# A change to a kernel

A Trainium2 kernel in raw Bass. Each change is traced through the code before it is run; then its result is given, and at the end why.

## The inputs

From the reference program:

~~~python
kernel_name = 'mk_decoder_preln_d4_seqx_r8_e7a077'
~~~

The reference program's inputs, by name, type and shape:

~~~text
x: float32 [8, 256, 128]
ctx_1024: float32 [8, 256, 128]
mask_Bx1xSxS2_ff0: float32 [8, 1, 256, 256]
L0_attn_w_attn: float32 [384, 128]
L0_attn_b_attn: float32 [384]
L0_attn_la_attn: float32 [32, 128]
L0_attn_lb_attn: float32 [384, 32]
L0_attn_w_proj: float32 [128, 128]
L0_attn_b_proj: float32 [128]
L0_attn_la_proj: float32 [32, 128]
L0_attn_lb_proj: float32 [128, 32]
L0_xattn_Wq: float32 [128, 128]
L0_xattn_bq: float32 [128]
L0_xattn_Wk: float32 [128, 128]
L0_xattn_bk: float32 [128]
L0_xattn_Wv: float32 [128, 128]
L0_xattn_bv: float32 [128]
L0_xattn_Wo: float32 [128, 128]
L0_xattn_bo: float32 [128]
L0_ffn_w_gate: int32 [384, 128]
L0_ffn_w_up: int32 [384, 128]
L0_ffn_w_down: int32 [128, 384]
L1_attn_Wq: float32 [128, 128]
L1_attn_Wk: float32 [128, 128]
L1_attn_Wv: float32 [128, 128]
L1_attn_Wo: float32 [128, 128]
L1_xattn_Wgq: float32 [64, 128]
L1_xattn_bgq: float32 [64]
L1_xattn_Wgk: float32 [64, 128]
L1_xattn_bgk: float32 [64]
L1_xattn_w_gate: float32 []
L1_xattn_b_gate: float32 []
L1_xattn_Wh: float32 [128, 128]
L1_xattn_bh: float32 [128]
L1_ffn_gate_w: float32 [8, 128]
L1_ffn_w1: float32 [8, 128, 512]
L1_ffn_w2: float32 [8, 512, 128]
L2_attn_Wq: float32 [128, 128]
L2_attn_Wk: float32 [128, 128]
L2_attn_Wv: float32 [128, 128]
L2_attn_Wo: float32 [128, 128]
L2_xattn_Wq: float32 [128, 128]
L2_xattn_Wk: float32 [128, 128]
L2_xattn_Wv: float32 [128, 128]
L2_ffn_gate_w: float32 [16, 128]
L2_ffn_w1: float32 [16, 128, 256]
L2_ffn_w2: float32 [16, 256, 128]
L3_xattn_wo_w: float32 [128, 128]
L3_xattn_wo_b: float32 [128]
L3_ffn_router_w: float32 [8, 128]
L3_ffn_expert_gate: float32 [8, 128, 256]
L3_ffn_expert_up: float32 [8, 128, 256]
L3_ffn_expert_down: float32 [8, 256, 128]
L3_ffn_shared_gate: float32 [128, 256]
L3_ffn_shared_up: float32 [128, 256]
L3_ffn_shared_down: float32 [256, 128]
~~~

## The kernel

This version passes the check below. Parts that the changes do not touch are left out, as marked.

~~~python
from contextlib import ExitStack
from dataclasses import dataclass
import numpy as np
import concourse.bass as bass
from concourse import mybir
F32 = mybir.dt.float32
BF16 = mybir.dt.bfloat16
I32 = mybir.dt.int32
U32 = mybir.dt.uint32
ALU = mybir.AluOpType
ACT = mybir.ActivationFunctionType
AX = mybir.AxisListType
P = 128
B, S, D = 8, 256, 128
TPB = S // P
NT = B * TPB
H, HD = 16, 8
VW = HD + 1
BIG = -1.0e30
# ... lines 20 to 25 stand in the diff
        self.sem, self.n = sem, n
    def credit(self, eng):
# ... lines 28 to 37 left out
    def step(self, ins):
        ins.then_inc(self.count.sem, 1)
        self.k += 1
        self.eng.wait_ge(self.count.sem, self.count.now(self.b, self.k))
# ... lines 42 to 57 left out
        def sb(name, shape, dt=F32):
            return ctx.enter_context(nc.sbuf_tensor(name, shape, dt))
# ... lines 60 to 68 left out
        self.ident = sb("ident", [P, P])
# ... lines 70 to 75 left out
def layernorm_scales(nc, mem, name, sem):
    with nc.Block() as block:
        @block.scalar
        def _(act):
# ... lines 80 to 82 left out
            nc.scalar.activation(mem.rstd[:], mem.lnv[:], ACT.Exp, scale=-0.5).then_inc(sem, 1)
# ... lines 84 to 111 left out
def load_and_turn(nc, mem, w, dram):
    with ExitStack() as ctx:
        sems = ctx.enter_context(Semaphores(nc))
        def sb(name, shape, dt=F32):
            return ctx.enter_context(nc.sbuf_tensor(name, shape, dt))
        def sem(name):
            return sems(name)
# ... lines 119 to 135 left out
        first, casts = sem("x_loaded"), sem("dequantized")
# ... lines 137 to 140 left out
        lane, kind = sb("lane", [P, P], I32), sb("lane_kind", [P, 3, P], I32)
        slot = sb("lane_slot", [P, 2, P])
# ... lines 143 to 190 left out
        with nc.Block() as block:
            @block.sync
            def _(sp):
                sp.dma_start(mem.x[:], dram["x"].rearrange("b (t p) d -> p (b t) d", p=P)).then_inc(first, 16)
                for dst, src in lora_loads:
                    sp.dma_start(dst, src).then_inc(s_lora, 16)
                for dst, src in ctx_loads:
                    sp.dma_start(dst, src).then_inc(s_ctx, 16)
                for dst, src in rest:
                    sp.dma_start(dst, src).then_inc(s_rest, 16)
            @block.gpsimd
            def _(pool):
                steps = Chain(pool, Count(built, 0))
                nc.gpsimd.iota(lane[:], pattern=[[0, P]], base=0, channel_multiplier=1).then_inc(lanes, 1)
                for dst in (mem.ident, mem.identb):
                    steps.step(nc.gpsimd.memset(dst[:], 0.0))
                    steps.step(nc.gpsimd.affine_select(out=dst[:], in_=dst[:], compare_op=ALU.not_equal, fill=1.0,
                                                       base=0, pattern=[[-1, P]], channel_multiplier=1))
                steps.step(nc.gpsimd.iota(w["offset"][:], pattern=[[1, P]], base=P, channel_multiplier=-1))
                steps.step(nc.gpsimd.iota(w["desc_int"][:], pattern=[[-1, 16]], base=16, channel_multiplier=0))
# ... lines 211 to 216 stand in the diff
                                                   fill=BIG, base=0, pattern=[[-1, P]], channel_multiplier=1))
                steps.step(nc.gpsimd.memset(w["strict"][:], 0.0))
                steps.step(nc.gpsimd.affine_select(out=w["strict"][:], in_=w["strict"][:], compare_op=ALU.is_gt,
                                                   fill=BIG, base=0, pattern=[[1, P]], channel_multiplier=-1))
# ... lines 221 to 227 left out
                steps.step(nc.gpsimd.affine_select(out=tri[half:P, 1, 3 * half:S], in_=tri[half:P, 1, 3 * half:S],
                                                   compare_op=ALU.is_ge, fill=BIG, base=0, pattern=[[-1, half]],
                                                   channel_multiplier=1))
                for dst in (w["sel"][:],):
                    steps.step(nc.gpsimd.memset(dst, 0.0))
                    for off in (0, 32):
                        steps.step(nc.gpsimd.affine_select(out=dst, in_=dst, compare_op=ALU.not_equal, fill=1.0,
                                                           base=-off, pattern=[[-1, H], [0, P]], channel_multiplier=1))
                steps.step(nc.gpsimd.memset(w["rows"][:], 1.0))
                steps.step(nc.gpsimd.affine_select(out=w["rows"][:], in_=w["rows"][:], compare_op=ALU.is_ge, fill=0.0, base=0,
                                                   pattern=[[-HD, H]], channel_multiplier=1))
                steps.step(nc.gpsimd.affine_select(out=w["rows"][:], in_=w["rows"][:], compare_op=ALU.is_ge, fill=0.0,
                                                   base=HD - 1, pattern=[[HD, H]], channel_multiplier=-1))
# ... lines 241 to 253 left out
                for a in range(2):
                    for r in range(2):
                        at = w["place"][:, a, :].rearrange("p (j r e) -> p j r e", j=4, r=2)[:, :, r, 0:HD]
                        steps.step(nc.gpsimd.affine_select(out=at, in_=at, compare_op=ALU.not_equal, fill=1.0, base=-64 * a - 32 * r,
                                                           pattern=[[-HD, 4], [-1, HD]], channel_multiplier=1))
                steps.step(nc.gpsimd.memset(w["spread"][:], 0.0))
                at = w["spread"][:].rearrange("p (i e) -> p i e", e=16)
                steps.step(nc.gpsimd.affine_select(out=at, in_=at, compare_op=ALU.not_equal, fill=1.0, base=-HD,
                                                   pattern=[[-16, 8], [0, 16]], channel_multiplier=1))
                w["built"] = steps.k
            @block.tensor
            def _(pe):
                pe.wait_ge(built, 4)
                pe.wait_ge(s_lora, 16 * len(lora_loads))
                for i, (src, dst) in enumerate(turns):
# ... lines 269 to 280 left out
                    nc.tensor.transpose(psum[i % rings][0:src.shape[1], 0:r], src, mem.ident[0:r, 0:r]).then_inc(turned, 1)
            @block.scalar
            def _(act):
                for dst, src in square_loads:
                    act.dma_start(dst, src).then_inc(s_square, 16)
                for dst, src in rest_act:
                    act.dma_start(dst, src).then_inc(s_rest, 16)
                for i, (src, dst) in enumerate(turns):
                    if not by_dve[i]:
                        act.wait_ge(turned, i + 1)
                        nc.scalar.copy(dst, psum[i % rings][0:src.shape[1], 0:src.shape[0]]).then_inc(moved_act, 1)
            @block.vector
            def _(dve):
# ... lines 294 to 299 left out
                steps.step(nc.vector.tensor_tensor(slot[:, 1, :], slot[:, 0, :], kind[:, 1, :], ALU.add))
                nc.vector.tensor_scalar(w["low4"][:], kind[:, 2, 0:1], 4.0, None, ALU.is_equal)
                for j in range(4):
                    nc.vector.tensor_scalar(w["rows4"][:, j:j + 1], kind[:, 0, 0:1], 8.0 * j, None, ALU.is_equal)
                    last = nc.vector.tensor_scalar(w["sel4"][:, j, :], slot[:, 1, :], float(j), None, ALU.is_equal)
                steps.step(last)
                dve.wait_ge(first, 16)
                for t in range(NT):
                    steps.step(nc.vector.bn_stats(mem.stats[:, t % 2, :], mem.x[:, t, :]))
                    steps.step(nc.vector.bn_aggr(mem.mv[:, t, :], mem.stats[:, t % 2, :]))
                dve.wait_ge(built, w["iotas"])
# ... lines 311 to 316 stand in the diff
                steps.step(nc.vector.tensor_scalar(w["offset"][:], w["offset"][:], 3, None, ALU.bitwise_and))
                steps.step(nc.vector.tensor_scalar(w["same"][:], w["offset"][:], 0.0, BIG, ALU.is_gt, ALU.mult))
                dve.wait_ge(s_ctx, 16 * len(ctx_loads))
                for j in range(3):
                    nc.vector.tensor_scalar(ffn_nat[:, j, :], ffn_int[:, j, :], float(np.float32(1.0 / 127.0)), None,
                                            ALU.mult).then_inc(casts, 1)
                for i, (src, dst) in enumerate(turns):
                    if by_dve[i]:
                        dve.wait_ge(turned, i + 1)
                        nc.vector.tensor_copy(dst, psum[i % rings][0:src.shape[1], 0:src.shape[0]]).then_inc(moved_dve, 1)
# ... lines 327 to 338 left out
def first_experts(w, dram):
    return [
# ... lines 341 to 346 stand in the diff
            (w["L2_ffn_w2"], dram["L2_ffn_w2"].rearrange("e (c f) d -> f e c d", f=P)),
            (w["L3_ffn_gate"][:, 0:8, :], dram["L3_ffn_expert_gate"].rearrange("e d f -> d e f")),
# ... lines 349 to 356 left out
class Hidden:
    near: object
    cross: object
# ... lines 360 to 366 stand in the diff
    SCORE_AT = ((0, 0), (2, 0), (2, 1), (2, 2), (0, 1), (0, 2))
    rope = wq_rot is not None
    biased = bo is not None
    with ExitStack() as ctx:
        sems = ctx.enter_context(Semaphores(nc))
        def sb(n, shape, dt=F32):
            return ctx.enter_context(nc.sbuf_tensor(f"{name}_{n}", shape, dt))
        def ps(n):
            return ctx.enter_context(nc.psum_tensor(f"{name}_{n}", [P, 512], F32))
        def sem(n):
            return sems(f"{name}_{n}")
        h = sb("h", [P, TPB, D])
        hT = sb("hT", [P, 2, S])
# ... lines 380 to 404 left out
        s_yT, s_out, s_x = sem("yT_ready"), sem("out_done"), sem("x_done")
        s_rq, s_rk = sem("q_roped"), sem("k_roped")
        chain = sem("dve_chain")
        w["late_count"] += 16 * len(loads)
        with nc.Block() as block:
            if loads:
                @block.sync
# ... lines 412 to 419 stand in the diff
                nc.gpsimd.memset(mx[:], 0.0).then_inc(consts, 1)
                pool.wait_ge(consts, 2)
# ... lines 422 to 424 left out
                def variants(src, dst, b, done):
                    for j in range(4):
                        last = nc.gpsimd.tensor_scalar(dst[:, b % 3, j, :], src[:, b % 3, :], w["rows4"][:, j:j + 1], None, ALU.mult)
                    last.then_inc(done, 1)
                for b in range(B):
# ... lines 430 to 446 left out
                    if biased:
# ... lines 448 to 450 left out
                        nc.gpsimd.tensor_tensor(at, at, out_bias[:].unsqueeze(1).to_broadcast([P, TPB, D]), ALU.add).then_inc(s_biased, 1)
            @block.tensor
            def _(pe):
# ... lines 454 to 472 left out
                def queries(b):
                    pe.wait_ge(s_hT, b + 1)
                    nc.tensor.matmul(psM[:, 0:S], wq, hT[:, b % 2, :], start=True, stop=True)
                    if rope:
                        nc.tensor.matmul(psM[:, S:2 * S], wq_rot, hT[:, b % 2, :], start=True, stop=True).then_inc(s_q, 1)
                    else:
                        nc.tensor.matmul(psM[:, S:2 * S], wk, source(b), start=True, stop=True).then_inc(s_q, 1)
                def keys(b):
                    pe.wait_ge(s_rq, b + 1)
                    nc.tensor.matmul(psM[:, 0:S], wk, hT[:, b % 2, :], start=True, stop=True)
                    nc.tensor.matmul(psM[:, S:2 * S], wk_rot, hT[:, b % 2, :], start=True, stop=True).then_inc(s_k, 1)
                def values(b):
# ... lines 485 to 489 left out
                    src = source(b)
# ... lines 491 to 529 left out
                def logits(b, n, a):
# ... lines 531 to 748 left out
            def _(dve):
# ... lines 750 to 778 left out
                def reduce(m):
                    b, p = divmod(m, SLOTS)
                    r0, k = SCORE_AT[p]
                    for a in range(2):
                        r = r0 + a
                        dve.wait_ge(s_score, 2 * m + a + 1)
                        if k == 0:
                            if b >= 1:
                                dve.wait_ge(s_mxt, b)
                            dst = mx[:, 0, r, 0:4]
                        else:
                            dst = part[:, k - 1, r, :]
                        nc.vector.tensor_reduce(dst, psS[a][:].rearrange("p (j n) -> p j n", j=4), AX.X, ALU.max).then_inc(s_red, 1)
                def first_reduce(k, r):
                    dve.wait_ge(s_score, 4 * k + r + 1)
                    dst = mx[:, 0, r, 0:4] if k == 0 else part[:, k - 1, r, :]
# ... lines 795 to 866 left out
        def sb(n, shape, dt=F32):
            return ctx.enter_context(nc.sbuf_tensor(f"{name}_{n}", shape, dt))
        def ps(n):
            return ctx.enter_context(nc.psum_tensor(f"{name}_{n}", [P, 512], F32))
        def sem(n):
            return sems(f"{name}_{n}")
# ... lines 873 to 898 left out
        s_yT, s_out, s_x = sem("yT_ready"), sem("out_done"), sem("x_done")
# ... lines 900 to 1255 left out
        def sb(n, shape, dt=F32):
            return ctx.enter_context(nc.sbuf_tensor(f"{name}_{n}", shape, dt))
        def ps(n):
            return ctx.enter_context(nc.psum_tensor(f"{name}_{n}", [P, 512], F32))
        def sem(n):
            return sems(f"{name}_{n}")
        h = sb("h", [P, TPB, D])
        hT = sb("hT", [P, 2, S])
# ... lines 1264 to 1280 left out
        s_raw, s_den, s_rest, s_yT, s_out, s_x = (sem("raw_ready"), sem("sums_spread"), sem("rest_ready"), sem("yT_ready"),
                                                  sem("out_done"), sem("x_done"))
# ... lines 1283 to 1626 left out
def lone_head(nc, mem, w, name, kind):
    gnosis, causal, dilated = kind == "gnosis", kind == "causal", kind == "dilated"
    KEYS = (P, S) if causal else (S, S)
    SC = float(D) ** -0.5 * (0.5 if gnosis else 1.0)
    HB, TB = 4, 3
    with ExitStack() as ctx:
        sems = ctx.enter_context(Semaphores(nc))
        def sb(n, shape, dt=F32):
            return ctx.enter_context(nc.sbuf_tensor(f"{name}_{n}", shape, dt))
        def ps(n):
            return ctx.enter_context(nc.psum_tensor(f"{name}_{n}", [P, 512], F32))
        def sem(n):
            return sems(f"{name}_{n}")
        h, hT = sb("h", [P, HB, TPB, D]), sb("hT", [P, TB, S])
# ... lines 1641 to 1651 left out
        s_mid, s_h, s_turn, s_hT = sem("centred"), sem("h_ready"), sem("h_turned"), sem("hT_ready")
# ... lines 1653 to 1657 left out
        s_y, s_yt, s_yT, s_out, s_x = sem("y_ready"), sem("y_turned"), sem("yT_ready"), sem("out_done"), sem("x_done")
        s_bn, s_bias, s_bias_kept, s_biased = sem("stats_chain"), sem("bias_spread"), sem("bias_kept"), sem("x_biased")
# ... lines 1660 to 1964 left out
def normalize_and_turn(nc, mem, w, name, hT, h_all=None, router=None):
    with ExitStack() as ctx:
        sems = ctx.enter_context(Semaphores(nc))
        def sb(n, shape, dt=F32):
            return ctx.enter_context(nc.sbuf_tensor(f"{name}_{n}", shape, dt))
# ... lines 1970 to 1973 left out
        psR = ctx.enter_context(nc.psum_tensor(f"{name}_psR", [P, 512], F32))
# ... lines 1975 to 1979 left out
        with nc.Block() as block:
# ... lines 1981 to 2005 left out
            def _(pe):
# ... lines 2007 to 2015 left out
                def batch(b, final):
                    if not final:
                        turn(b + 1)
                    if router:
                        gate, n, logits = router
# ... lines 2021 to 2041 left out
def experts(nc, mem, w, name, members, func, gates=None, stats=True):
# ... lines 2043 to 2048 left out
    with ExitStack() as ctx:
        sems = ctx.enter_context(Semaphores(nc))
        def sb(n, shape, dt=F32):
            return ctx.enter_context(nc.sbuf_tensor(f"{name}_{n}", shape, dt))
# ... lines 2053 to 2058 left out
        psG, psU, psY = ps("psG"), ps("psU") if glu else None, ps("psY")
# ... lines 2060 to 2066 left out
        with nc.Block() as block:
            @block.tensor
            def _(pe):
# ... lines 2070 to 2081 left out
                with pe.Fori(0, B) as b:
                    for u, (j, g) in enumerate(units):
                        source, w1, wup, _, _ = members[j]
# ... lines 2085 to 2097 left out
            def _(act):
                s_act.credit(act)
                act.preload_act_table(func)
                with act.Fori(0, B) as b:
                    for u, (j, g) in enumerate(units):
                        n = len(g)
                        act.wait_ge(s_up.sem, s_up.now(b, u + 1))
                        if glu:
                            act.wait_ge(s_hid.sem, s_hid.now(b, back(u, U) + 1))
                            dst = act_out[:, u % 2, 0:n, :]
                        else:
                            act.wait_ge(s_down.sem, s_down.now(b, back(j, J) + 1))
                            dst = hid[:, j % 2, g[0]:g[0] + n, :]
# ... lines 2111 to 2151 left out
def turn_and_route(nc, mem, w, name, gate, n, logits, hT=None, h_all=None):
    CHUNK = 4
    CHUNKS = NT // CHUNK
    with ExitStack() as ctx:
        sems = ctx.enter_context(Semaphores(nc))
        def sb(name_, shape, dt=F32):
            return ctx.enter_context(nc.sbuf_tensor(f"{name}_{name_}", shape, dt))
        def ps(name_):
            return ctx.enter_context(nc.psum_tensor(f"{name}_{name_}", [P, 512], F32))
        def sem(name_):
            return sems(f"{name}_{name_}")
        if h_all is None:
            h_all = sb("h", [P, NT, D])
        if hT is None:
            hT = sb("hT", [P, NT * P])
# ... lines 2167 to 2207 left out
def choose_by_expert(nc, mem, w, name, logits, place, place_rows, gate_rows, E, keep):
    with ExitStack() as ctx:
        sems = ctx.enter_context(Semaphores(nc))
        def sb(n, shape, dt=F32):
            return ctx.enter_context(nc.sbuf_tensor(f"{name}_{n}", shape, dt))
        def sem(n):
            return sems(f"{name}_{n}")
        R = B * E
        mx, total = sb("mx", [P, NT, 1]), sb("total", [P, NT, 1])
        ex, ready = sb("exp", [P, NT, E]), sb("probs", [P, TPB, B, E])
        rows, left = sb("rows", [R, S]), [sb(f"left{i}", [R, S]) for i in range(2)]
        best, mark, marked = sb("best", [R, 8]), sb("mark", [R, S]), sb("marked", [P, TPB, R])
        psR = ctx.enter_context(nc.psum_tensor(f"{name}_psR", [P, 512], F32))
# ... lines 2221 to 2272 left out
def chosen_experts(nc, mem, w, name, h_all, place, place_rows, gate_rows, w1, w2, spread_at, E, keep):
    CHUNKS, PAIRS = w1.shape[2] // P, B // 2
    R = B * E
    with ExitStack() as ctx:
        sems = ctx.enter_context(Semaphores(nc))
        def sb(n, shape, dt=F32):
            return ctx.enter_context(nc.sbuf_tensor(f"{name}_{n}", shape, dt))
        def ps(n):
            return ctx.enter_context(nc.psum_tensor(f"{name}_{n}", [P, 512], F32))
        def sem(n):
            return sems(f"{name}_{n}")
# ... lines 2284 to 2287 left out
        psU, psY, psB, psX = ([ps(f"{n}{i}") for i in range(2)] for n in ("psU", "psY", "psB", "psX"))
        s_pick, s_in, s_inner = sem("picked"), sem("gathered"), sem("inner_ready")
        s_up, s_hid, s_down, s_y = sem("up_done"), sem("hidden_ready"), sem("down_done"), sem("y_ready")
        s_wide, s_gate, s_put, s_out, s_x, s_bn = sem("widened"), sem("gates_wide"), sem("put_ready"), sem("out_done"), sem("x_done"), sem("stats_done")
        with nc.Block() as block:
# ... lines 2293 to 2331 left out
            def _(pe):
# ... lines 2333 to 2351 left out
                def up(e, c):
# ... lines 2353 to 2355 left out
                    nc.tensor.matmul(psU[u % 2][:], w1[:, e, c * P:(c + 1) * P], inner[:, e, :], start=True, stop=True).then_inc(s_up, 1)
                def down(e):
                    pe.wait_ge(s_hid, (e + 1) * CHUNKS)
                    if e >= 2:
                        pe.wait_ge(s_y, e - 1)
# ... lines 2361 to 2365 left out
                def scatter(c):
                    pe.wait_ge(s_put, (c + 1) * E)
                    if c >= 1:
                        pe.wait_ge(s_x, 2 * c)
# ... lines 2370 to 2388 left out
                pe.wait_ge(s_y, E)
# ... lines 2390 to 2392 left out
            def _(act):
                act.preload_act_table(ACT.Gelu)
                def keep_y(e):
                    act.wait_ge(s_down, e + 1)
                    nc.scalar.copy(inner[:, e, :], psY[e % 2][:]).then_inc(s_y, 1)
                def keep_gates(i):
# ... lines 2399 to 2401 left out
                    nc.scalar.copy(wide[:, i % 2, :], psB[i % 2][:, S:2 * S]).then_inc(s_gate, 1)
                for b in range(B):
                    act.wait_ge(s_in, b + 1)
                    nc.scalar.copy(inner[:, :, b * keep:(b + 1) * keep], psX[b % 2][:].rearrange("p (e k) -> p e k", e=E)).then_inc(s_inner, 1)
# ... lines 2406 to 2416 left out
def first_best(nc, steps, w, probs, best, equal, key, onehot, n):
    wide = [P, NT, n]
    steps.step(nc.vector.tensor_reduce(best, probs, AX.X, ALU.max))
    steps.step(nc.vector.tensor_tensor(equal, probs, best.to_broadcast(wide), ALU.is_equal))
    desc = w["desc"][:, 0:n].unsqueeze(1).to_broadcast(wide)
# ... lines 2422 to 2428 stand in the diff
            return ctx.enter_context(nc.sbuf_tensor(f"{name}_{n}", shape, dt))
        def sem(n):
            return sems(f"{name}_{n}")
# ... lines 2432 to 2434 left out
        val, key = [sb(f"val{i}", [P, NT, 1]) for i in range(2)], [sb(f"key{i}", [P, NT, 1]) for i in range(2)]
        total, rank, at, fits = (sb(n, [P, NT, 1]) for n in ("total", "rank", "at", "fits"))
        ahead = sb("ahead", [P, NT, E])
        psR = ctx.enter_context(nc.psum_tensor(f"{name}_psR", [P, 2, NT, E], F32))
        chain, e_done, ranked, counted = sem("chain"), sem("exp_done"), sem("ranked"), sem("counted")
        with nc.Block() as block:
            @block.scalar
# ... lines 2442 to 2447 stand in the diff
                nc.tensor.matmul(psR[:, 0, :, :], w["earlier"][:], count[:], start=True, stop=True)
                nc.tensor.matmul(psR[:, 1, :, :], w["ones"][:], count[:], start=True, stop=True).then_inc(ranked, 1)
            @block.vector
            def _(dve):
# ... lines 2452 to 2455 left out
                first_best(nc, steps, w, probs[:], val[0][:], equal[:], key[0][:], one[0][:], E)
                steps.step(nc.vector.scalar_tensor_tensor(rest[:], one[0][:], -2.0, probs[:], ALU.mult, ALU.add))
                first_best(nc, steps, w, rest[:], val[1][:], equal[:], key[1][:], one[1][:], E)
                nc.vector.tensor_tensor(count[:], one[0][:], one[1][:], ALU.add).then_inc(counted, 1)
                steps.step(nc.vector.tensor_tensor(total[:], val[0][:], val[1][:], ALU.add))
                steps.step(nc.vector.tensor_scalar(total[:], total[:], 1e-6, None, ALU.add))
# ... lines 2462 to 2467 stand in the diff
                    steps.step(nc.vector.tensor_tensor(ahead[:, t, :], ahead[:, t - 1, :], psR[:, 1, t - 1, :], ALU.add))
                steps.step(nc.vector.tensor_tensor(ahead[:], ahead[:], psR[:, 0, :, :], ALU.add))
                for i in range(2):
# ... lines 2471 to 2485 stand in the diff
    with ExitStack() as ctx:
        sems = ctx.enter_context(Semaphores(nc))
        def sb(n, shape, dt=F32):
            return ctx.enter_context(nc.sbuf_tensor(f"{name}_{n}", shape, dt))
        def ps(n):
# ... lines 2491 to 2535 stand in the diff
                    pe.wait_ge(s_load[c % 3], 16 * (c // 3 + 1))
# ... lines 2537 to 2543 stand in the diff
                    for k in range(UNITS):
# ... lines 2545 to 2548 left out
                        nc.tensor.matmul(psU[u % 3][:, 0:capacity], w1[:, 2 * c + j, f * P:(f + 1) * P],
                                         xT[:, c % 2, j * capacity:(j + 1) * capacity], start=True, stop=True).then_inc(s_up, 1)
                def down(c):
                    pe.wait_ge(s_hid, UNITS * (c + 1))
                    if c >= 1:
                        pe.wait_ge(s_y, c)
                    at = 0
                    for t in range(TILES):
# ... lines 2557 to 2565 left out
                        first = t * P - j * capacity
# ... lines 2567 to 2581 left out
            def _(act):
                act.preload_act_table(ACT.Gelu)
                for c in range(PAIRS):
                    for k in range(UNITS):
# ... lines 2586 to 2589 left out
                        nc.scalar.activation(hid[:, c % 2, k, :], psU[u % 3][:, 0:capacity], ACT.Gelu).then_inc(s_hid, 1)
            @block.vector
            def _(dve):
                def keep_rows(c):
# ... lines 2594 to 2616 stand in the diff
                        last = nc.vector.bn_stats(mem.stats[:, t, :], mem.x[:, b * TPB + t, :])
                    last.then_inc(s_bn, 1)
                    dve.wait_ge(s_bn, 2 * b + 1)
                    for t in range(TPB):
                        last = nc.vector.bn_aggr(mem.mv[:, b * TPB + t, :], mem.stats[:, t, :])
                    last.then_inc(s_bn, 1)
                    dve.wait_ge(s_bn, 2 * b + 2)
                keep_rows(0)
                for c in range(PAIRS + 1):
                    if c + 1 < PAIRS:
# ... lines 2627 to 2632 left out
def one_expert(nc, mem, w, name, hT, h_all, logits, packed, unpacked, out, E):
    CHUNK = 4
    CHUNKS = NT // CHUNK
    WIDE = CHUNK * P
    TILES = NT + E - 1
    GROUPS = (TILES + CHUNK - 1) // CHUNK
# ... lines 2639 to 2645 left out
    with ExitStack() as ctx:
        sems = ctx.enter_context(Semaphores(nc))
        def sb(n, shape, dt=F32):
            return ctx.enter_context(nc.sbuf_tensor(f"{name}_{n}", shape, dt))
        def ps(n):
            return ctx.enter_context(nc.psum_tensor(f"{name}_{n}", [P, 512], F32))
        def sem(n):
            return sems(f"{name}_{n}")
# ... lines 2654 to 2656 left out
        before = [sb(f"ahead{i}", [P, 8 + NT, E]) for i in range(2)]
        ends = [sb(f"ends{i}", [P, 1, 4 + E]) for i in range(2)]
        used = sb("used", [P, 1, E], I32)
        slot = sb("slot", [P, NT], U32)
        past, expert, offset = sb("past", [P, TILES, E]), sb("expert", [P, TILES, 1]), sb("expert_offset", [P, TILES], I32)
        act_out, hid = sb("act_out", [P, 2, WIDE]), sb("hidden", [P, 2, PARTS, WIDE])
        xe, xT, y = sb("rows", [P, TILES, D]), sb("rowsT", [P, 2, WIDE]), sb("y", [P, TILES, D])
        back_rows = sb("back_rows", [P, NT, D])
        mine = sb("weights", [P, RING, ONE])
        common = every[:, E * ONE:(E + 1) * ONE]
        psG, psU, psY = ([ps(f"{n}{i}") for i in range(2)] for n in ("psG", "psU", "psY"))
        psR, psX = ps("psR"), ps("psX")
        chain, e_done, s_one, s_ranked = sem("chain"), sem("exp_done"), sem("chosen"), sem("ranked")
        s_scaled, s_slot, s_offset, s_scatter = sem("rows_scaled"), sem("slots_ready"), sem("offsets_ready"), sem("scattered")
        s_load, s_store = [sem(f"rows_loaded{j}") for j in range(GROUPS)], sem("y_stored")
        s_up, s_act, s_hid, s_down, s_add = (sem(n) for n in ("up_done", "act_ready", "hidden_ready", "down_done", "shared_added"))
        s_turned, s_xT, s_back, s_x, s_out = (sem(n) for n in ("rows_turned", "rowsT_ready", "rows_back", "x_done", "stored"))
        s_tup, s_tact, s_thid, s_tdown, s_y = (sem(n) for n in ("tile_up", "tile_act", "tile_hidden", "tile_down", "y_ready"))
        s_mine = sem("weights_copied")
        backs = [s_back] + [sem(f"rows_back{c}") for c in range(1, CHUNKS)]
        def group(j):
            return range(CHUNK * j, min(CHUNK * (j + 1), TILES))
        def rows_of(buffer, j):
            g = group(j)
            return buffer[P * g[0]:P * (g[-1] + 1), :].rearrange("(t p) d -> p t d", p=P)
        def down_group(i):
            return i // CHUNK
        with nc.Block() as block:
            @block.gpsimd
            def _(pool):
                pool.wait_ge(s_slot, 1)
                for t in range(NT):
                    if t % CHUNK == 0:
                        pool.wait_ge(s_scaled, t // CHUNK + 1)
                    nc.gpsimd.indirect_dma_start(packed, bass.IndirectOffsetOnAxis(ap=slot[:, t:t + 1], axis=0),
                                                 h_all[:, t, :], None).then_inc(s_scatter, 16)
                pool.wait_ge(s_offset, 1)
                for i in range(TILES):
# ... lines 2695 to 2697 left out
                    nc.gpsimd.tensor_copy(mine[:, i % RING, :], every[:, bass.ds(at, ONE)]).then_inc(s_mine, 1)
                pool.wait_ge(s_store, 16 * GROUPS)
                for t in range(NT):
                    nc.gpsimd.indirect_dma_start(back_rows[:, t, :], None, unpacked,
                                                 bass.IndirectOffsetOnAxis(ap=slot[:, t:t + 1], axis=0)).then_inc(backs[t // CHUNK], 16)
            @block.sync
            def _(sp):
                sp.wait_ge(s_scatter, 16 * NT)
                for j in range(GROUPS):
                    sp.dma_start(xe[:, group(j)[0]:group(j)[-1] + 1, :], rows_of(packed, j)).then_inc(s_load[j], 16)
                for j in range(GROUPS):
                    sp.wait_ge(s_y, j + 1)
                    sp.dma_start(rows_of(unpacked, j), y[:, group(j)[0]:group(j)[-1] + 1, :]).then_inc(s_store, 16)
                final = out.rearrange("b (t p) d -> p (b t) d", p=P)
                for c in range(CHUNKS):
                    sp.wait_ge(s_x, c + 1)
# ... lines 2714 to 2810 left out
            def _(dve):
# ... lines 2812 to 2824 left out
                def keep_rows(j):
# ... lines 2826 to 2829 left out
                    nc.vector.tensor_copy(xT[:, j % 2, 0:n], psX[:, 0:n]).then_inc(s_xT, 1)
# ... lines 2831 to 2864 left out
                nc.vector.tensor_copy(slot[:], rank[:, :, 0]).then_inc(s_slot, 1)
# ... lines 2866 to 2872 left out
                nc.vector.tensor_scalar(offset[:], expert[:, :, 0], float(E - 1), float(ONE), ALU.min, ALU.mult).then_inc(s_offset, 1)
# ... lines 2874 to 2883 left out
                for c in range(CHUNKS):
# ... lines 2885 to 2887 left out
                    nc.vector.tensor_tensor(mem.x[:, at, :], mem.x[:, at, :], back_rows[:, at, :], ALU.add).then_inc(s_x, 1)
def decoder(nc, dram, out):
    with ExitStack() as ctx:
        def sb(name, shape, dt=F32):
            return ctx.enter_context(nc.sbuf_tensor(name, shape, dt))
        mem = Mem(nc, ctx)
# ... lines 2894 to 2915 left out
        w["offset"] = sb("offset", [P, P], I32)
        w["sel"], w["nm"] = sb("sel", [P, H, P], BF16), sb("neg_max", [P, S], BF16)
        w["rows"] = sb("head_rows", [P, H])
# ... lines 2919 to 2921 left out
        w["neg_tri"], w["neg_ones"], w["ones"], w["earlier"] = (sb(n, [P, P]) for n in ("neg_tri", "neg_ones", "ones", "earlier"))
        w["count"], w["count_int"] = sb("count_from_one", [P, GN]), sb("count_int", [P, GN], I32)
# ... lines 2924 to 2931 stand in the diff
        at, tb = w["causal"][:], w["trinity"]
        causal = Hidden(at, None, at, (at, None, at))
        trinity = Hidden(tb[:, 0, 0:P], tb[:, 1, 0:P], tb[:, 1, P:S], (tb[:, 0, 0:P], tb[:, 1, 0:P], tb[:, 1, P:S]))
        qk = float(HD) ** -0.5
# ... lines 2936 to 2943 stand in the diff
            normalize_and_turn(nc, mem, w, "L0n", hT)
            experts(nc, mem, w, "L0f", [(hT, w["L0_ffn_w_gate"][:], w["L0_ffn_w_up"][:], w["L0_ffn_w_down"][:], None)], ACT.Silu)
        stick_heads(nc, mem, w, "L1a", wq=w["L1_attn_Wq"][:], wk=w["L1_attn_Wk"][:], wv=w["L1_attn_Wv"][:],
                    wo=w["L1_attn_Wo"][:], probs_at=w["scores"][:, 0:2 * 2 * 3 * 512], scale=qk)
        lone_head(nc, mem, w, "L1x", "gnosis")
        keep = int(2.0 * S / 8)
        with nc.sbuf_tensor("h1", [P, NT, D], F32) as h_all, nc.sbuf_tensor("logits1", [P, NT, 8], F32) as logits, \
                nc.sbuf_tensor("place1", [P, TPB, B * 8], F32) as place, nc.sbuf_tensor("place_rows1", [B * 8, S], BF16) as place_rows, \
                nc.sbuf_tensor("gate_rows1", [B * 8, S], F32) as gate_rows:
            turn_and_route(nc, mem, w, "L1n", w["L1_ffn_gate_w"][:], 8, logits, h_all=h_all)
            choose_by_expert(nc, mem, w, "L1r", logits, place, place_rows, gate_rows, 8, keep)
            chosen_experts(nc, mem, w, "L1f", h_all, place, place_rows, gate_rows, w["L1_ffn_w1"], w["L1_ffn_w2"],
                           w["scores"][:, 0:(B // 2) * 8 * S], 8, keep)
        quad_heads(nc, mem, w, "L2a", wq=w["L2_attn_Wq"][:], wq_rot=w["L2_attn_Wq_rot"][:], wk=w["L2_attn_Wk"][:],
# ... lines 2958 to 2975 stand in the diff
        "L0_ffn_w_up", "L0_ffn_w_down", "L1_attn_Wq", "L1_attn_Wk", "L1_attn_Wv", "L1_attn_Wo", "L1_xattn_Wgq",
        "L1_xattn_bgq", "L1_xattn_Wgk", "L1_xattn_bgk", "L1_xattn_w_gate", "L1_xattn_b_gate", "L1_xattn_Wh",
        "L1_xattn_bh", "L1_ffn_gate_w", "L1_ffn_w1", "L1_ffn_w2", "L2_attn_Wq", "L2_attn_Wk", "L2_attn_Wv", "L2_attn_Wo",
        "L2_xattn_Wq", "L2_xattn_Wk", "L2_xattn_Wv", "L2_ffn_gate_w", "L2_ffn_w1", "L2_ffn_w2", "L3_xattn_wo_w",
# ... lines 2980 to 3003 left out
~~~

## The check

Each version is built for the chip and then run in the instruction-level simulator with its race detector on. The run must end, and the outputs must be finite and agree with the reference within bounds. A version can fail by a data race, a semaphore race, a deadlock, NaN or inf, wrong values, a read of memory that it has not written, or a refusal by the build. The simulator fills memory that was never written with NaN and refuses most reads of bytes that still belong to an earlier tile.

## Change 1, to the kernel above

~~~diff
--- before.py
+++ after.py
@@ -20,6 +20,8 @@
 LEAST = -3.0e38
 SLOTS2 = 16 * 320
 ROWS2 = SLOTS2 + 2 * B * S
+ROW2 = P + 2
+TILES3 = B * S // P + 7
 EPS = 1e-5
 class Count:
     def __init__(self, sem, n):
@@ -211,6 +213,7 @@
                 steps.step(nc.gpsimd.iota(w["count_int"][:], pattern=[[1, GN]], base=1, channel_multiplier=0))
                 steps.step(nc.gpsimd.iota(w["token_int"][:], pattern=[[B * S, 2], [P, NT]], base=0, channel_multiplier=1))
                 steps.step(nc.gpsimd.iota(w["tile_int"][:], pattern=[[P, NT + 7]], base=0, channel_multiplier=0))
+                steps.step(nc.gpsimd.iota(w["blank_int"][:], pattern=[[P, SLOTS2 // P]], base=2 * B * S, channel_multiplier=1))
                 w["iotas"] = steps.k
                 steps.step(nc.gpsimd.memset(w["causal"][:], 0.0))
                 steps.step(nc.gpsimd.affine_select(out=w["causal"][:], in_=w["causal"][:], compare_op=ALU.is_ge,
@@ -311,6 +314,8 @@
                 steps.step(nc.vector.tensor_copy(w["desc"][:], w["desc_int"][:]))
                 steps.step(nc.vector.tensor_copy(w["count"][:], w["count_int"][:]))
                 steps.step(nc.vector.tensor_copy(w["token"][:], w["token_int"][:]))
+                steps.step(nc.vector.memset(w["blank"][:], 0.0))
+                steps.step(nc.vector.tensor_copy(w["blank"][:, :, 0], w["blank_int"][:]))
                 steps.step(nc.vector.tensor_copy(w["tile_at"][:], w["tile_int"][:]))
                 steps.step(nc.vector.tensor_scalar(w["slot_int"][:], lane[:, 0:1], GN - 1, None, ALU.bitwise_and))
                 steps.step(nc.vector.tensor_scalar(w["slot_col"][:], w["slot_int"][:], 1.0, None, ALU.add))
@@ -341,6 +346,17 @@
         (w["L1_ffn_w1"], dram["L1_ffn_w1"].rearrange("e d f -> d e f")),
         (w["L1_ffn_w2"], dram["L1_ffn_w2"].rearrange("e (c f) d -> f e c d", f=P)),
     ]
+def blanks(w):
+    def rows(buffer, n, a, b):
+        return buffer[0:n, a:b].rearrange("(a p) d -> p a d", p=P)
+    def zeros(n):
+        return w["zeros"][:].unsqueeze(1).to_broadcast([P, n // P, D])
+    return [
+        (rows(w["packed"], SLOTS2, 0, D), zeros(SLOTS2)),
+        (rows(w["packed"], SLOTS2, D, ROW2), w["blank"][:]),
+        (rows(w["unpacked"], 2 * B * S, 0, D), zeros(2 * B * S)),
+        (rows(w["sorted"], TILES3 * P, 0, D), zeros(TILES3 * P)),
+    ]
 def last_experts(w, dram):
     return [
             (w["L2_ffn_w1"], dram["L2_ffn_w1"].rearrange("e d f -> d e f")),
@@ -360,7 +376,7 @@
     far: object
     scores: tuple
 def quad_heads(nc, mem, w, name, *, wq, wk, wv, wo, wq_rot=None, wk_rot=None, bq=None, bk=None, bv=None, bo=None,
-               cross=False, mask, scale, loads=(), clear=None):
+               cross=False, mask, scale, loads=(), clear=()):
     KINDS = ((0, 0), (1, 0), (1, 1))
     SLOTS, ITEMS, SLOT = 6, 12, 32
     RING = 3
@@ -412,8 +428,8 @@
                 def _(sp):
                     for dst, src in loads:
                         sp.dma_start(dst, src).then_inc(w["late"], 16)
-                    if clear:
-                        sp.dma_start(clear[0], clear[1]).then_inc(clear[2], 16)
+                    for dst, src in clear:
+                        sp.dma_start(dst, src).then_inc(w["zeroed"], 16)
             @block.gpsimd
             def _(pool):
                 nc.gpsimd.memset(v[:], 0.0).then_inc(consts, 1)
@@ -2422,7 +2438,7 @@
     steps.step(nc.vector.tensor_tensor(equal, equal, desc, ALU.mult))
     steps.step(nc.vector.tensor_reduce(key, equal, AX.X, ALU.max))
     steps.step(nc.vector.tensor_tensor(onehot, desc, key.to_broadcast(wide), ALU.is_equal))
-def slots_of_two(nc, mem, w, name, logits, weight, slot, home, E, capacity):
+def slots_of_two(nc, mem, w, name, logits, rows, slot, E, capacity):
     with ExitStack() as ctx:
         sems = ctx.enter_context(Semaphores(nc))
         def sb(n, shape, dt=F32):
@@ -2442,6 +2458,9 @@
             def _(act):
                 act.preload_act_table_set("natural_log_exp_and_others")
                 nc.scalar.activation(probs[:], logits[:], ACT.Exp, scale=-1.0).then_inc(e_done, 1)
+                for c in range(4):
+                    at = slice(c * NT // 4, (c + 1) * NT // 4)
+                    nc.scalar.copy(rows[:, 1, at, 0:D], rows[:, 0, at, 0:D])
             @block.tensor
             def _(pe):
                 pe.wait_ge(counted, 1)
@@ -2462,6 +2481,8 @@
                 steps.step(nc.vector.reciprocal(total[:], total[:]))
                 for i in range(2):
                     steps.step(nc.vector.tensor_tensor(val[i][:], val[i][:], total[:], ALU.mult))
+                for i in range(2):
+                    steps.step(nc.vector.tensor_copy(rows[:, i, :, D], w["token"][:, i, :]))
                 dve.wait_ge(ranked, 1)
                 steps.step(nc.vector.memset(ahead[:], 0.0))
                 for t in range(1, NT):
@@ -2471,15 +2492,13 @@
                     steps.step(nc.vector.tensor_tensor(equal[:], ahead[:], one[i][:], ALU.mult))
                     steps.step(nc.vector.tensor_reduce(rank[:], equal[:], AX.X, ALU.add))
                     steps.step(nc.vector.tensor_scalar(fits[:], rank[:], float(capacity) - 0.5, None, ALU.is_lt))
-                    steps.step(nc.vector.tensor_tensor(weight[:, i, :], val[i][:, :, 0], fits[:, :, 0], ALU.mult))
+                    steps.step(nc.vector.tensor_tensor(rows[:, i, :, D + 1], val[i][:, :, 0], fits[:, :, 0], ALU.mult))
                     steps.step(nc.vector.scalar_tensor_tensor(at[:], key[i][:], -float(capacity), rank[:], ALU.mult, ALU.add))
-                    steps.step(nc.vector.scalar_tensor_tensor(home[:, i, :], at[:, :, 0], float(E * capacity), fits[:, :, 0],
-                                                              ALU.add, ALU.mult))
                     steps.step(nc.vector.tensor_tensor(at[:], at[:], w["token"][:, i, :].unsqueeze(2), ALU.subtract))
                     steps.step(nc.vector.tensor_tensor(at[:], at[:], fits[:], ALU.mult))
                     steps.step(nc.vector.tensor_tensor(at[:], at[:], w["token"][:, i, :].unsqueeze(2), ALU.add))
                     steps.step(nc.vector.tensor_scalar(slot[:, i, :], at[:, :, 0], float(E * capacity), None, ALU.add))
-def slot_experts(nc, mem, w, name, h_all, weight, slot, home, w1, w2, packed, unpacked, E, capacity):
+def slot_experts(nc, mem, w, name, rows, slot, w1, w2, packed, unpacked, E, capacity):
     PAIRS, CHUNKS = E // 2, w1.shape[2] // P
     TILES = 2 * capacity // P
     UNITS = 2 * CHUNKS
@@ -2491,45 +2510,48 @@
             return ctx.enter_context(nc.psum_tensor(f"{name}_{n}", [P, 512], F32))
         def sem(n):
             return sems(f"{name}_{n}")
-        xe, xT = sb("rows", [P, 3, TILES, D]), sb("rowsT", [P, 2, 2 * capacity])
+        xe, xT = sb("rows", [P, 3, TILES, ROW2]), sb("rowsT", [P, 2, 2 * capacity])
         hid, y = sb("hidden", [P, 2, UNITS, capacity]), sb("y", [P, 2, TILES, D])
-        back_rows = sb("back_rows", [P, NT, 2, D])
+        side, ids = sb("side", [P, 4, TILES, 2]), sb("ids", [P, 4, TILES], U32)
+        back_rows = sb("back_rows", [P, 2, NT, D])
         psX, psU, psY = [ps(f"psX{i}") for i in range(2)], [ps(f"psU{i}") for i in range(3)], [ps(f"psY{i}") for i in range(2)]
         s_scatter, s_load, s_store = sem("scattered"), [sem(f"rows_loaded{i}") for i in range(3)], [sem(f"y_stored{i}") for i in range(2)]
         s_turned, s_xT, s_up, s_hid, s_down, s_y = (sem(n) for n in (
             "rows_turned", "rowsT_ready", "up_done", "hidden_ready", "down_done", "y_ready"))
         s_back = [sem(f"rows_back{b}") for b in range(B)]
-        s_x, s_bn, s_mid = sem("x_done"), sem("stats_done"), sem("first_added")
+        s_x, s_bn, s_side = sem("x_done"), sem("stats_done"), sem("side_kept")
         def rows_of(buffer, c):
             return buffer[2 * capacity * c:2 * capacity * (c + 1), :].rearrange("(t p) d -> p t d", p=P)
         with nc.Block() as block:
             @block.gpsimd
             def _(pool):
-                pool.wait_ge(w["zeroed"], 16)
+                pool.wait_ge(w["zeroed"], 16 * len(blanks(w)))
                 for t in range(NT):
                     for i in range(2):
                         nc.gpsimd.indirect_dma_start(packed, bass.IndirectOffsetOnAxis(ap=slot[:, i, t:t + 1], axis=0),
-                                                     h_all[:, t, :], None).then_inc(s_scatter, 16)
-                for i in range(2):
-                    pool.wait_ge(s_store[i], 16 * (PAIRS // 2))
-                for t in range(NT):
-                    for i in range(2):
-                        nc.gpsimd.indirect_dma_start(back_rows[:, t, i, :], None, unpacked,
-                                                     bass.IndirectOffsetOnAxis(ap=home[:, i, t:t + 1], axis=0)).then_inc(s_back[t // TPB], 16)
+                                                     rows[:, i, t, :], None).then_inc(s_scatter, 16)
+                for c in range(PAIRS):
+                    pool.wait_ge(s_y, c + 1)
+                    for t in range(TILES):
+                        nc.gpsimd.indirect_dma_start(unpacked, bass.IndirectOffsetOnAxis(ap=ids[:, c % 4, t:t + 1], axis=0),
+                                                     y[:, c % 2, t, :], None).then_inc(s_store[c % 2], 16)
             @block.sync
             def _(sp):
                 def load(c):
                     if c >= 3:
                         sp.wait_ge(s_turned, c - 2)
+                        sp.wait_ge(s_side, c - 2)
                     sp.dma_start(xe[:, c % 3, :, :], rows_of(packed, c)).then_inc(s_load[c % 3], 16)
                 sp.wait_ge(s_scatter, 16 * 2 * NT)
-                for c in range(3):
+                for c in range(PAIRS):
                     load(c)
-                for c in range(PAIRS):
-                    if c + 3 < PAIRS:
-                        load(c + 3)
-                    sp.wait_ge(s_y, c + 1)
-                    sp.dma_start(rows_of(unpacked, c), y[:, c % 2, :, :]).then_inc(s_store[c % 2], 16)
+                for i in range(2):
+                    sp.wait_ge(s_store[i], 16 * TILES * (PAIRS // 2))
+                for b in range(B):
+                    for i in range(2):
+                        first = i * B * S + b * S
+                        sp.dma_start(back_rows[:, i, b * TPB:(b + 1) * TPB, :],
+                                     unpacked[first:first + S, :].rearrange("(t p) d -> p t d", p=P)).then_inc(s_back[b], 16)
             @block.tensor
             def _(pe):
                 def turn(c):
@@ -2537,7 +2559,7 @@
                     if c >= 1:
                         pe.wait_ge(s_xT, c)
                     for t in range(TILES):
-                        last = nc.tensor.transpose(psX[t // 4][:, t % 4 * P:(t % 4 + 1) * P], xe[:, c % 3, t, :], mem.ident[:])
+                        last = nc.tensor.transpose(psX[t // 4][:, t % 4 * P:(t % 4 + 1) * P], xe[:, c % 3, t, 0:D], mem.ident[:])
                     last.then_inc(s_turned, 1)
                 def up(c):
                     pe.wait_ge(s_xT, c + 1)
@@ -2594,23 +2616,25 @@
                     dve.wait_ge(s_turned, c + 1)
                     if c >= 2:
                         dve.wait_ge(s_up, UNITS * (c - 1))
+                    nc.vector.tensor_copy(ids[:, c % 4, :], xe[:, c % 3, :, D])
+                    nc.vector.tensor_copy(side[:, c % 4, :, :], xe[:, c % 3, :, D:ROW2]).then_inc(s_side, 1)
                     nc.vector.tensor_copy(xT[:, c % 2, 0:4 * P], psX[0][:])
                     nc.vector.tensor_copy(xT[:, c % 2, 4 * P:TILES * P], psX[1][:, 0:(TILES - 4) * P]).then_inc(s_xT, 1)
                 def keep_y(c):
                     dve.wait_ge(s_down, c + 1)
                     if c >= 2:
-                        dve.wait_ge(s_store[c % 2], 16 * (c // 2))
-                    half = TILES // 2
-                    nc.vector.tensor_copy(y[:, c % 2, 0:half, :], psY[0][:, 0:half * P].rearrange("p (t d) -> p t d", d=D))
-                    nc.vector.tensor_copy(y[:, c % 2, half + 1:TILES, :], psY[0][:, half * P:2 * half * P].rearrange("p (t d) -> p t d", d=D))
-                    nc.vector.tensor_copy(y[:, c % 2, half, :], psY[1][:, 0:D]).then_inc(s_y, 1)
+                        dve.wait_ge(s_store[c % 2], 16 * TILES * (c // 2))
+                    dve.wait_ge(s_side, c + 1)
+                    for t in range(TILES):
+                        k = t - (t > TILES // 2)
+                        made = psY[1][:, 0:D] if t == TILES // 2 else psY[0][:, k * P:(k + 1) * P]
+                        last = nc.vector.tensor_scalar(y[:, c % 2, t, :], made, side[:, c % 4, t, 1:2], None, ALU.mult)
+                    last.then_inc(s_y, 1)
                 def add(b):
-                    dve.wait_ge(s_back[b], 16 * 2 * TPB)
+                    dve.wait_ge(s_back[b], 16 * 2)
+                    at = slice(b * TPB, (b + 1) * TPB)
                     for i in range(2):
-                        for t in range(b * TPB, (b + 1) * TPB):
-                            last = nc.vector.scalar_tensor_tensor(mem.x[:, t, :], back_rows[:, t, i, :], weight[:, i, t:t + 1], mem.x[:, t, :],
-                                                                  ALU.mult, ALU.add)
-                        last.then_inc(s_x, 1)
+                        nc.vector.tensor_tensor(mem.x[:, at, :], mem.x[:, at, :], back_rows[:, i, at, :], ALU.add).then_inc(s_x, 1)
                         dve.wait_ge(s_x, 2 * b + i + 1)
                 def stats(b):
                     for t in range(TPB):
@@ -2924,8 +2948,10 @@
         w["slot_col"], w["slot_int"] = sb("slot_column", [P, 1]), sb("slot_int", [P, 1], I32)
         w["desc"], w["desc_int"] = sb("desc", [P, 16]), sb("desc_int", [P, 16], I32)
         w["token"], w["token_int"], w["zeros"] = sb("token", [P, 2, NT]), sb("token_int", [P, 2, NT], I32), sb("zeros", [P, D])
+        w["blank"], w["blank_int"] = sb("blank_ids", [P, SLOTS2 // P, 2]), sb("blank_int", [P, SLOTS2 // P], I32)
         w["tile_at"], w["tile_int"] = sb("tile_at", [P, NT + 7]), sb("tile_int", [P, NT + 7], I32)
-        w["packed"], w["unpacked"] = (nc.dram_tensor(n, (r, D), F32, kind="Internal").ap() for n, r in (("packed_rows", ROWS2), ("unpacked_rows", SLOTS2)))
+        w["packed"], w["unpacked"] = (nc.dram_tensor(n, (ROWS2, d), F32, kind="Internal").ap() for n, d in (("packed_rows", ROW2), ("unpacked_rows", D)))
+        w["sorted"] = nc.dram_tensor("sorted_rows", (TILES3 * P, D), F32, kind="Internal").ap()
         w["zeroed"] = ctx.enter_context(nc.semaphore("rows_zeroed"))
         w["late"] = ctx.enter_context(nc.semaphore("experts_loaded"))
         load_and_turn(nc, mem, w, dram)
@@ -2936,8 +2962,7 @@
         W0 = w["L0_attn_w_attn"]
         quad_heads(nc, mem, w, "L0a", wq=W0[:, 0:P], wk=W0[:, P:2 * P], wv=W0[:, 2 * P:3 * P], wo=w["L0_attn_w_proj"][:],
                    bq=0, bk=1, bv=2, bo=0, mask=causal, scale=qk, loads=first_experts(w, dram),
-                   clear=(w["packed"][0:SLOTS2, :].rearrange("(a p) d -> p a d", p=P),
-                          w["zeros"][:].unsqueeze(1).to_broadcast([P, SLOTS2 // P, D]), w["zeroed"]))
+                   clear=blanks(w))
         quad_heads(nc, mem, w, "L0x", wq=w["L0_xattn_Wq"][:], wk=w["L0_xattn_Wk"][:], wv=w["L0_xattn_Wv"][:],
                    wo=w["L0_xattn_Wo"][:], bq=3, bk=4, bv=5, bo=1, cross=True, mask=trinity, scale=qk)
         with nc.sbuf_tensor("hT0", [P, NT * P], F32) as hT:
@@ -2958,18 +2983,17 @@
                    wk_rot=w["L2_attn_Wk_rot"][:], wv=w["L2_attn_Wv"][:], wo=w["L2_attn_Wo"][:], mask=causal, scale=qk, loads=last_experts(w, dram))
         lone_head(nc, mem, w, "L2x", "causal")
         capacity = int(1.25 * B * S * 2 / 16)
-        with nc.sbuf_tensor("h2", [P, NT, D], F32) as h_all, nc.sbuf_tensor("logits2", [P, NT, 16], F32) as logits, \
-                nc.sbuf_tensor("weight2", [P, 2, NT], F32) as weight, nc.sbuf_tensor("slot2", [P, 2, NT], U32) as slot, \
-                nc.sbuf_tensor("home2", [P, 2, NT], U32) as home:
-            turn_and_route(nc, mem, w, "L2n", w["L2_ffn_gate_w"][:], 16, logits, h_all=h_all)
-            slots_of_two(nc, mem, w, "L2r", logits, weight, slot, home, 16, capacity)
-            slot_experts(nc, mem, w, "L2f", h_all, weight, slot, home, w["L2_ffn_w1"], w["L2_ffn_w2"], w["packed"], w["unpacked"], 16, capacity)
+        with nc.sbuf_tensor("h2", [P, 2, NT, ROW2], F32) as rows, nc.sbuf_tensor("logits2", [P, NT, 16], F32) as logits, \
+                nc.sbuf_tensor("slot2", [P, 2, NT], U32) as slot:
+            turn_and_route(nc, mem, w, "L2n", w["L2_ffn_gate_w"][:], 16, logits, h_all=rows[:, 0, :, 0:D])
+            slots_of_two(nc, mem, w, "L2r", logits, rows, slot, 16, capacity)
+            slot_experts(nc, mem, w, "L2f", rows, slot, w["L2_ffn_w1"], w["L2_ffn_w2"], w["packed"], w["unpacked"], 16, capacity)
         lone_head(nc, mem, w, "L3a", "dilated")
         masked_heads(nc, mem, w, "L3x", wo=w["L3_xattn_wo_w"][:], bo=3, dram_mask=dram["mask_Bx1xSxS2_ff0"], probs_at=w["scores"][:])
         with nc.sbuf_tensor("hT3", [P, NT * P], F32) as hT, nc.sbuf_tensor("h3", [P, NT, D], F32) as h_all, \
                 nc.sbuf_tensor("logits3", [P, NT, 8], F32) as logits:
             turn_and_route(nc, mem, w, "L3n", w["L3_ffn_router_w"][:], 8, logits, hT=hT, h_all=h_all)
-            one_expert(nc, mem, w, "L3f", hT, h_all, logits, w["packed"], w["unpacked"], out, 8)
+            one_expert(nc, mem, w, "L3f", hT, h_all, logits, w["sorted"], w["unpacked"], out, 8)
 _INS = ["x", "ctx_1024", "mask_Bx1xSxS2_ff0", "L0_attn_w_attn", "L0_attn_b_attn", "L0_attn_la_attn", "L0_attn_lb_attn",
         "L0_attn_w_proj", "L0_attn_b_proj", "L0_attn_la_proj", "L0_attn_lb_proj", "L0_xattn_Wq", "L0_xattn_bq",
         "L0_xattn_Wk", "L0_xattn_bk", "L0_xattn_Wv", "L0_xattn_bv", "L0_xattn_Wo", "L0_xattn_bo", "L0_ffn_w_gate",
~~~

### Trace

1. Hunks in order.
- Constants: `ROW2` = 130, `TILES3` = 16 + 7 = 23.
- `load_and_turn`: a Pool iota into `blank_int`; a DVE memset and copy into `blank`.
- `blanks(w)`: four clearing copies, into `packed` (two column ranges), `unpacked` and `sorted`.
- `quad_heads`: `clear` becomes a list, every copy adding 16 to `zeroed`.
- `slots_of_two`: ACT duplicates rows; DVE writes columns D and D+1; `home` and `weight` go.
- `slot_experts`: 130-wide `xe`; new rings `side` and `ids` of depth 4; Pool scatters `y` by `ids`; SP loads `back_rows`; `s_side` is new; `s_store` counts 80 per pair.
- `decoder`: new tensors, `unpacked` has ROWS2 rows, `sorted` serves `one_expert`.

2. Is `blank` ready and correct? The iota precedes `w["iotas"] = steps.k`, and DVE waits `built` at that count. Value = 4096 + 128a + p, with a from 0 to 39, so row r holds 4096 + r. The memset and the copy are each passed through `steps.step`, so the column write follows the memset.

3. Do the clears match their wait? Four copies give 64; Pool waits `16 * len(blanks(w))` = 64, the full total. Sources: `w["zeros"]` was already read by the old clear, and `blank` is written in an earlier Block. Narrow clear: 128 × 40 runs of 8 bytes, 320 per engine over 16 engines. That is far below the 65,535 descriptors per engine which the Trainium skill gives in "DMA: Bandwidth & Descriptors".

4. Are row numbers in bounds and unique? Capacity = int(1.25·2048·2/16) = 320, E·capacity = 5120. A fitting row goes below 5120; one that does not fit goes to 5120 + token, at most 9215, and ROWS2 = 9216. Scattering back, real ids run 0..4095 and blank ids 4096..9215, inside `unpacked`'s 9216 rows. No index repeats. Tokens without a slot read the zeros of `unpacked[0:4096]`.

5. `slots_of_two`: ACT writes `rows[:, 1, at, 0:D]` for tiles 0–3, 4–7, 8–11, 12–15. DVE writes columns 128 and 129. Do these collide? The bytes are disjoint. ACT's source came from `turn_and_route`, a previous Block. The copies carry no increment, so their visibility rests on the Block end, as `rstd` in `layernorm_scales` appears to. How `turn_and_route` reshapes its `h_all` argument is in lines left out; nothing is concluded from it.

6. The `xe` ring, depth 3. `load(3)` waits `s_turned` ≥ 1 and `s_side` ≥ 1, so turn(0) and the copies of `xe[:, 0, :, D:ROW2]` are done. `load(7)` asks 5 and 5, covering pair 4. The `ids` copy stands before the `side` copy on the same queue, and `s_side` is on the later one. The ring holds.

7. The `y` ring, depth 2. TILES = 5, PAIRS = 8. Pool adds 5·16 = 80 per pair. `keep_y(2)` waits `s_store[0]` ≥ 80, all of pair 0; `keep_y(7)` waits `s_store[1]` ≥ 240, pairs 1, 3 and 5. Pair 2's scatters start only after `s_y` ≥ 3, so they cannot fill pair 0's count. SP finally waits 320 on both. `back_rows`: two loads per batch, `add(b)` waits 32. These counts close.

8. Is there a cycle of waits? SP's loads need PE and DVE; keep_y needs Pool's stores of two pairs earlier; Pool needs `s_y`. Nothing earlier on Pool waits on SP's store reads. No cycle appears.

9. The `side` ring, depth 4: written in `keep_rows(c)` and read in `keep_y(c)`, both on DVE, with `s_side` ≥ c + 1 before the read. The printed loop runs `range(PAIRS + 1)` and guards `c + 1 < PAIRS`, with `keep_rows(0)` in front. Nine trips for eight pairs fit `keep_rows(c + 1)` and then `keep_y(c - 1)`; the body itself is left out. In that order slot c%4 is rewritten at pair c + 4, after `keep_y(c)`. The order comes through PE: `down(c + 1)` waits `s_y` ≥ c + 1, `turn(c + 4)` comes after it on PE, and `keep_rows(c + 4)` waits `s_turned` ≥ c + 5.

10. The `ids` ring, depth 4: written by DVE in `keep_rows(c)`, but read by Pool's indirect DMA after `s_y` ≥ c + 1. What keeps `keep_rows(4)`, which rewrites `ids[:, 0, :]`, behind scatter 0? Its printed waits are `s_turned` ≥ 5 and `s_up` ≥ 3·UNITS. Turn 4 needs load 4, which needs `s_turned` and `s_side` ≥ 2. None of these comes from Pool.

11. Does an earlier DVE wait cover it? Trips: trip 1 keep_rows(2), keep_y(0); trip 2 keep_rows(3), keep_y(1); trip 3 keep_rows(4), keep_y(2). The wait proving scatter 0 finished is in `keep_y(2)`, after the rewrite. `keep_y(0)` and `keep_y(1)` wait on no store. For m = 5, `keep_y(2)` is past, proving pair 0, but slot 1 needs pair 1. At m = 7, `keep_y(4)` proves pair 2, but slot 3 needs pair 3. It is one pair short every time.

12. Can PE supply the order indirectly? The printed `down(c)` waits `s_hid` and `s_y` ≥ c, and `s_y` says only that DVE wrote `y`. Pool's only signal back is `s_store`, whose waits are in `keep_y` and at SP's tail. Even if offsets are read at descriptor generation, nothing tells DVE that generation has happened. The engines run independently and meet only through semaphores, as the Trainium skill's "Trainium Architecture — The Big Picture" says.

13. The remaining place: `one_expert` uses `sorted` with 23·128 rows, matching NT + E − 1 = 23 tiles, cleared long before. The SBUF total cannot be formed from the printed lines.

14. Weighing: addresses, counts and values agree. The fault is DVE rewriting `ids[:, c % 4, :]` while the indirect scatter four pairs back may still read it. It rests on the loop order inferred in step 9. A detector that follows semaphore order should report it at pair 4; stale timing alone might hide it from values. The forecast is a data race.

Verdict before the run: it fails with a data race (chance of passing: 21 in 100).

### Result

The version failed with a data race.

~~~text
RaceCondition: Single-core race (core 0)
WRITE(L2f_ids) without proper synchronization with prior op READ(L2f_ids) that updates L2f_y_stored0 to 16, but this WRITE only waited on L2f_y_stored0 >= 0 since its last clear or decrement (156 increments before that are not counted).
Prior Instruction I-13441 :  PL DMACopy out=[dt.float32@unpacked_rows_set:[[128, 9216], [1, 128]]] in=[dt.float32@L2f_y_set:[[1280, 128], [1, 128]], dt.uint32@L2f_ids_set:[[20, 128], [1, 1]], R[Pool_last_index_13439]] queue=qPoolDynamic mode=Copy oob_is_err=True cce_op=AluOpType.bypass single_packet=False ant_dge_precooked=False  update:S[L2f_y_stored0]+=16
Current Instruction I-13974 : DVE TensorCopy wait:S[L2f_up_done]>=12 out=[dt.uint32@L2f_ids_set:[[20, 128], [1, 5]]] in=[dt.float32@L2f_rows_set+778:[[1950, 128], [130, 5]]] 
~~~

## Trying a fix

Steps 10 and 11 found it. The message's prior read, I-13441, is the Pool scatter of pair 0, adding to `L2f_y_stored0`; DVE's I-13974 rewrites `L2f_ids` in `keep_rows(4)`. A wait before that copy must cover pair c - 4, whose last scatter brings `s_store[c % 2]` to 80·(c//2 - 1).

~~~diff
--- before.py
+++ after.py
@@ -2617,4 +2617,6 @@
                     if c >= 2:
                         dve.wait_ge(s_up, UNITS * (c - 1))
+                    if c >= 4:
+                        dve.wait_ge(s_store[c % 2], 16 * TILES * (c // 2 - 1))
                     nc.vector.tensor_copy(ids[:, c % 4, :], xe[:, c % 3, :, D])
                     nc.vector.tensor_copy(side[:, c % 4, :, :], xe[:, c % 3, :, D:ROW2]).then_inc(s_side, 1)
~~~

The added waits ask 80, 80, 160 and 160 for pairs 4 to 7, the full totals through pair c - 4. The next scatters on each semaphore need `s_y` from a `keep_y` that likely follows, so they cannot fill a count early. Pool needs only `s_y` of pair c - 4, already written, so no cycle forms, and no space is added. A fault in the later pairs, the return loads or `one_expert` could still show. Chance of passing: 83 in 100.

The patched version passed the check.

The run confirms that the waits end the reported race and build no deadlock; the patched version was not run on a chip. The patch cures the fault. In the inferred loop order each wait asks the count that `keep_y(c - 2)` asks next, so what it gives up is the overlap of pair c's copies in `keep_rows` with pair c - 4's scatters. In that order an `ids` ring of depth 5 would be another mend, which no run tested.

## Why change 1 failed

The deciding rule is in the architecture page of the Trainium skill: engines run in parallel and meet only through semaphores. Before the change the Pool's indirect DMAs took their row numbers from `slot` and `home`, both filled in an earlier Block and not rewritten while they were read. A chip has the same missing order; a late scatter could send a row to pair 4's address. How often that strikes is not run.

The trace in hindsight. The forecast was right, and steps 10 and 11, which decide it, hold. Step 5's likening to `rstd` has no support in the printed lines: that write carries `.then_inc(sem, 1)`, so it is no example of a write without an increment. Steps 9 and 11 rested on a loop body left out; the message and the pass of the patched version fit the order they inferred. Step 5's open point on `turn_and_route` is settled for the simulator: the patched version leaves its call as the change wrote it, and the check passed. No second fault showed.

To carry over. When a new ring is filled by one engine and read by another engine's indirect DMA as its offsets, find the wait on that DMA's completion and check that the refill is ordered after it, in the writer's own queue or through another engine's semaphore. A completion wait that guards the data buffer may come only after the offsets are overwritten.
